# A change to a kernel

A Trainium2 kernel in raw Bass. Each change is traced through the code before it is run; then its result is given, and at the end why.

## The inputs

The reference program's inputs, by name, type and shape:

~~~text
x: float32 [6250, 256]
src: int32 [200000]
dst: int32 [200000]
edge_attr_128: float32 [200000, 128]
node_vec1: float32 [6250, 1]
node_vec1_n2: float32 [6250, 1]
L0_gnn_z_in: float32 [512, 256]
L0_gnn_z_out: float32 [512, 256]
L0_gnn_W_cent: float32 [1, 256]
L0_gnn_b_cent: float32 [256]
L0_gnn_W_vor: float32 [1, 256]
L0_gnn_b_vor: float32 [256]
L0_gnn_W_sum: float32 [128, 256]
L0_gnn_b_sum: float32 [256]
L0_ffn_router_w: float32 [8, 256]
L0_ffn_w1: float32 [8, 256, 256]
L0_ffn_b1: float32 [8, 256]
L0_ffn_w2: float32 [8, 256, 256]
L0_ffn_b2: float32 [8, 256]
L1_gnn_Wq: float32 [256, 256]
L1_gnn_bq: float32 [256]
L1_gnn_Wk: float32 [256, 256]
L1_gnn_bk: float32 [256]
L1_gnn_Wv: float32 [256, 256]
L1_gnn_bv: float32 [256]
L1_gnn_Wo: float32 [256, 256]
L1_gnn_bo: float32 [256]
L1_ffn_Wr: float32 [256, 8]
L1_ffn_br: float32 [8]
L1_ffn_W1: float32 [8, 256, 512]
L1_ffn_b1: float32 [8, 512]
L1_ffn_W2: float32 [8, 512, 256]
L1_ffn_b2: float32 [8, 256]
L1_ffn_gamma: float32 [256]
L1_ffn_beta: float32 [256]
~~~

## The kernel

This version passes the check below. Parts that the changes do not touch are left out, as marked.

~~~python
from contextlib import ExitStack
import concourse.bass as bass
from concourse import mybir
F32 = mybir.dt.float32
BF16 = mybir.dt.bfloat16
I32 = mybir.dt.int32
U32 = mybir.dt.uint32
ALU = mybir.AluOpType
ACT = mybir.ActivationFunctionType
AX = mybir.AxisListType
P = 128
N = 6250
E = 200000
D = 256
FE = 128
NB = -(-N // P)
LASTP = N - (NB - 1) * P
CB = 7
NC = NB // CB
CN = CB * P
HEADS = 8
HD = D // HEADS
HW = HD + 1
KW = D + HEADS * HW
SW = HEADS * HW + HEADS
# ... lines 26 to 30 left out
LP = 125
EC = E // LP
KC = 2048
KEYS = P * KC
NODE0 = 1000
SPARE = NB * P
PADBIT = 13
DUMMY = ((SPARE + NODE0) << 18) | (1 << PADBIT)
GB = 8
L1 = 1568
LH = L1 // 2
KH = KC // 2
B1 = L1 // GB
RING1 = 4
RING_OH = 12
PLACES = P * L1
SUMROWS = PLACES + P + 1
S = 4
L2 = 1712
RP = L2 // S
ROWS = P * RP
RB = 4
SB = RB * S
B2 = RP // RB
# ... lines 55 to 57 left out
STROWS = ROWS + P + 1
QROWS = ROWS + NB * P
PADS = 3
class Steps:
    def __init__(self, eng, sem):
        self.eng, self.sem, self.n = eng, sem, 0
# ... lines 64 to 68 left out
    def then(self, ins):
        self.add(ins)
        self.wait()
# ... lines 72 to 76 left out
def allocate(nc, ctx):
# ... lines 78 to 80 left out
    m.sem = lambda name: ctx.enter_context(nc.semaphore(name))
    m.sort_sems = [m.sem(name) for name in ("sort_steps", "sort_turned", "sort_halves")]
    m.bank = [ctx.enter_context(nc.psum_tensor(f"bank{k}", [P, 512], F32)) for k in range(8)]
# ... lines 84 to 88 left out
    m.flip = sb("flip", [P, 8])
    m.trash1 = sb("trash1", [P, 1])
    m.trash2 = sb("trash2", [P, 1])
    m.outdeg = sb("outdeg", [P, NB])
    m.has = sb("has", [P, NB])
    m.lastpos = sb("lastpos", [P, 2, NB], I32)
    m.hashalf = sb("hashalf", [P, 2, NB])
    m.lastrow = sb("lastrow", [P, NB], I32)
    m.firstrow = sb("firstrow", [P, NB], I32)
    m.zidx = sb("zidx", [P, 2, NB], I32)
    m.idx2 = sb("idx2", [P, L2], I32)
    m.padneg = sb("padneg", [P, L2])
# ... lines 101 to 103 left out
    m.q0idx = sb("q0idx", [P, 1], I32)
    m.big = sb("big", [P, 46400])
    return m
def cut(region, at, *dims, dt=None):
# ... lines 108 to 113 left out
    if dt is not None:
        v = v.bitcast(dt)
    names = "abcd"[:len(dims)]
    if len(dims) > 1:
# ... lines 118 to 127 stand in the diff
        self.done = self.base + self.final
        self.turn_done = self.turn0 + 7 * 2 * self.banks
        self.half_done = self.half0 + 7 * (self.banks + self.banks // 2)
    def flipped(self, j):
        return 1 + self.in_rows + sum(2 + self.bits + i for i in range(j)) + 1
    def turned(self, j):
        return self.flipped(j) + 1 + j
    def buf(self, n):
# ... lines 136 to 143 stand in the diff
    each = 2.5 * plan.width / KC
    def halves(x, d):
        return x.rearrange("p (g two d) -> p g two d", two=2, d=d)
    def step(d, mirrored):
        src, dst = halves(plan.buf(n), d), halves(plan.buf(n + 1), d)
        dve.wait_ge(s_step, plan.base + n)
        if mirrored:
            v.tensor_tensor(dst[:, :, 0, :], src[:, :, 0, :], src[:, :, 1, ::-1], ALU.min)
            v.tensor_tensor(dst[:, :, 1, :], src[:, :, 1, :], src[:, :, 0, ::-1], ALU.max).then_inc(s_step, 1)
# ... lines 153 to 159 stand in the diff
        d = 1 << (k - 1)
        step(d, d > 1)
        n += 1
        yield each
        while d > 1:
            d //= 2
            step(d, False)
            n += 1
# ... lines 168 to 174 stand in the diff
        d = 1 << j
        to = plan.buf(n + 1)
        for b in range(nb):
# ... lines 178 to 183 stand in the diff
        ins.then_inc(s_step, 1)
        n += 1
        yield 2 * each
        while d > 1:
            d //= 2
            step(d, False)
            n += 1
            yield each
        assert n == plan.turned(j)
# ... lines 193 to 198 stand in the diff
        ins.then_inc(s_step, 1)
        n += 1
        yield 2 * each
        d = pairs // 2
        while d >= 1:
            step(d, False)
            n += 1
            yield each
# ... lines 207 to 213 stand in the diff
        for b in range(plan.banks):
            for q in range(4 * b, 4 * b + 4):
                tr = pe.transpose(bank[b][:, (q % 4) * P:(q % 4 + 1) * P], x[:, q * P:(q + 1) * P], m.ident[:, :])
            tr.then_inc(s_turn, 1)
        x = plan.buf(plan.turned(j))
        pe.wait_ge(s_step, plan.base + plan.turned(j))
        for b in plan.order():
# ... lines 221 to 228 stand in the diff
            act.wait_ge(s_turn, plan.turn0 + 2 * nb * j + b + 1)
            upper = bank[b][:, :].rearrange("p (g two d) -> p g two d", two=2, d=d)[:, :, 1, :]
            nc.scalar.activation(half[:, b * 256:(b + 1) * 256].rearrange("p (g d) -> p g d", d=d), upper,
                                 ACT.Copy).then_inc(s_half, 1)
        for b in range(nb // 2):
            act.wait_ge(s_turn, plan.turn0 + 2 * nb * j + nb + 2 * b + 2)
            nc.scalar.activation(half[:, b * 512:(b + 1) * 512], bank[b + nb // 2][:, :], ACT.Copy).then_inc(s_half, 1)
def layout_first(m):
# ... lines 237 to 240 left out
    z.half, at = cut(m.big, at, 1024)
    z.src, at = cut(m.big, at, EC, dt=I32)
    z.dst, at = cut(m.big, at, EC, dt=I32)
    z.eid, at = cut(m.big, at, EC, dt=I32)
    z.t1, at = cut(m.big, at, LH + 1, dt=I32)
    z.idx1, at = cut(m.big, at, L1, dt=I32)
    z.goes1, at = cut(m.big, at, L1)
    z.last1, at = cut(m.big, at, 2, 3)
    z.prev1, at = cut(m.big, at, 1, dt=I32)
    z.pint, at = cut(m.big, at, 1, dt=I32)
    z.bits, at = cut(m.big, at, 8, dt=I32)
    z.rows, at = cut(m.big, at, RING1, GB, FE)
    z.zeros, at = cut(m.big, at, 1024)
    z.iota_jt, at = cut(m.big, at, P, GB, dt=BF16)
    z.zb, at = cut(m.big, at, P, dt=BF16)
    z.nlo, at = cut(m.big, at, EC, dt=BF16)
    z.nhi, at = cut(m.big, at, EC, dt=BF16)
# ... lines 258 to 265 left out
    z.saved, at = cut(m.big, at, FE)
# ... lines 267 to 269 left out
    z.nrow_i, at = cut(m.big, at, P, dt=I32)
    z.ends, at = cut(m.big, at, 3)
    z.offs, at = cut(m.big, at, 3)
    z.table, at = cut(m.big, at, 3, P, dt=I32)
    z.trash, at = cut(m.big, at, 2, P, dt=I32)
    z.node, at = cut(m.big, at, NB)
    z.turned, at = cut(m.big, at, 7, 64)
    z.tmp, at = cut(m.big, at, 2, NB)
    z.padk, at = cut(m.big, at, NB, dt=I32)
    z.t2, at = cut(m.big, at, L2 + 1, dt=I32)
    z.prev2, at = cut(m.big, at, 1, dt=I32)
    z.rown, at = cut(m.big, at, RP)
    z.rowi, at = cut(m.big, at, RP, dt=I32)
    z.tails = []
    for _half in range(2):
        q, at = tail_layout(m, at, FE)
# ... lines 286 to 288 left out
def onehot_layout(m, at):
    q = Mem()
    q.lo, at = cut(m.big, at, P, GB, dt=BF16)
    q.hi, at = cut(m.big, at, 64, GB, dt=BF16)
    return q, at
def make_keys(v, st, z, h, part):
    xi, yi = z.x[:, 0:KH].bitcast(I32), z.y[:, 0:KH].bitcast(I32)
# ... lines 296 to 299 left out
def read_places(v, st, z, h):
    own = slice(h * LH, (h + 1) * LH)
    st.then(v.tensor_scalar(z.idx1[:, own], z.t1[:, 0:LH], (1 << 18) - 1, None, ALU.bitwise_and))
    st.then(v.tensor_scalar(z.t1, z.t1, 18, None, ALU.logical_shift_right))
    st.add(v.tensor_tensor(z.goes1[:, h * LH + 1:(h + 1) * LH], z.t1[:, 1:LH], z.t1[:, 0:LH - 1], ALU.is_equal))
    st.then(v.tensor_scalar(z.prev1, z.prev1, 18, None, ALU.logical_shift_right))
    st.add(v.tensor_scalar(z.last1[:, h, 0:2], z.t1[:, LH - 1:LH + 1], float(-NODE0), None, ALU.add))
    st.then(v.tensor_scalar(z.last1[:, h, 2:3], z.prev1, float(-NODE0), None, ALU.add))
def load_places(q, t, z, h, s_loaded):
    at = h * P * KH
# ... lines 310 to 322 stand in the diff
    s_keys, s_t1 = sem("keys1_stored"), sem("keys1_loaded")
    with nc.Block() as block:
        @block.gpsimd
        def _(pool):
            st = Steps(pool, s_pc)
            st.add(pool.iota(z.eid, [[1, EC]], base=0, channel_multiplier=EC))
# ... lines 329 to 338 left out
            st.add(pool.iota(m.trash1[:, :], [[0, 1]], base=PLACES, channel_multiplier=1,
                             allow_small_or_imprecise_dtypes=True))
            st.add(pool.iota(m.trash2[:, :], [[0, 1]], base=ROWS, channel_multiplier=1,
                             allow_small_or_imprecise_dtypes=True))
            st.add(pool.iota(z.node, [[P, NB]], base=0, channel_multiplier=1, allow_small_or_imprecise_dtypes=True))
            st.add(pool.memset(z.zeros, 0.0))
            st.add(pool.memset(z.zb, 0.0))
            st.add(pool.memset(f.nodes, 0.0))
            st.add(pool.memset(z.trash[:, 0, :], PLACES + P))
            st.add(pool.memset(z.trash[:, 1, :], ROWS + P))
            st.wait()
            for k in range(GB):
# ... lines 351 to 353 left out
        def _(sp):
# ... lines 355 to 358 left out
            sp.wait_ge(s_step, plan.done)
            sp.dma_start(t["keys1"][0:P * KH].rearrange("(p k) -> p k", p=P),
                         plan.buf(plan.final).bitcast(I32)).then_inc(s_keys, 16)
            sp.wait_ge(s_keys, 16)
            load_places(sp, t, z, 0, s_t1)
            sp.wait_ge(s_in2, 16)
        @block.vector
        def _(dve):
# ... lines 367 to 371 left out
            st.add(v.memset(z.x[:, 0:KH].bitcast(I32), DUMMY))
            dve.wait_ge(s_pc, 2)
            for j in range(8):
                st.add(v.tensor_scalar(z.bits[:, j:j + 1], z.pint, j, 1, ALU.logical_shift_right, ALU.bitwise_and))
            st.wait()
            st.then(v.tensor_copy(m.flip[:, :], z.bits))
            st.then(v.tensor_scalar(m.flip[:, :], m.flip[:, :], -2.0, 1.0, ALU.mult, ALU.add))
            st.then(v.tensor_copy(z.half[:, 0:8], m.flip[:, :]))
            st.add(v.tensor_tensor(m.flip[:, 0:7], z.half[:, 0:7], z.half[:, 1:8], ALU.mult))
# ... lines 381 to 387 stand in the diff
        @block.tensor
        def _(pe):
            pe.wait_ge(s_cst, 1)
# ... lines 391 to 397 stand in the diff
    q = Tail()
    q.cont, at = cut(m.big, at, 1)
    q.same, at = cut(m.big, at, 1)
    q.rep, at = cut(m.big, at, 1)
    q.look, at = cut(m.big, at, 1, dt=I32)
    q.row_i, at = cut(m.big, at, 1, dt=I32)
    q.row_f, at = cut(m.big, at, 1)
    q.to, at = cut(m.big, at, 1)
    q.to_i, at = cut(m.big, at, 1, dt=I32)
# ... lines 407 to 409 left out
def tail_groups(dve, v, st, q, last, bank, s_need, s_turned, s_look, done=0):
# ... lines 411 to 414 left out
    st.then(v.scalar_tensor_tensor(out=q.rep, in0=q.same, scalar=0.5, in1=q.cont, op0=ALU.is_lt, op1=ALU.mult))
# ... lines 416 to 419 left out
def tail_places(dve, v, st, q, trash):
    st.then(v.tensor_copy(q.row_f, q.row_i))
    st.then(v.tensor_scalar(q.row_f, q.row_f, trash, None, ALU.subtract))
    st.then(v.tensor_tensor(q.row_f, q.row_f, q.rep, ALU.mult))
    st.then(v.tensor_tensor(q.to, q.row_f, trash, ALU.add))
# ... lines 425 to 431 stand in the diff
    s_oh, s_ohfree, s_hist = sem("count_onehots_ready"), sem("count_onehots_free"), sem("counts_ready")
    s_pre, s_offs, s_turn5 = sem("prefix_ends"), sem("prefix_offsets"), sem("prefix_turned")
    s_tab, s_tabst = sem("tables_ready"), sem("tables_stored")
# ... lines 435 to 445 stand in the diff
            for b in range(B1):
                r = b % RING1
                if b == B1 // 2:
                    pool.wait_ge(s_late, 1)
                if b >= RING1:
                    pool.wait_ge(s_st[r], 16 * (b // RING1))
                    pool.wait_ge(s_scan, GB * (b - RING1 + 1))
                for k in range(GB):
                    c = b * GB + k
                    pool.indirect_dma_start(out=z.rows[:, r, k, :], out_offset=None, in_=w["edge_attr_128"][:, :],
                                            in_offset=bass.IndirectOffsetOnAxis(ap=z.idx1[:, c:c + 1], axis=0)
                                            ).then_inc(s_g[r], 16)
            pool.wait_ge(s_tabst, 96)
            for h, q in enumerate(z.tails):
                pool.wait_ge(s_look, h + 1)
                pool.indirect_dma_start(out=q.row_i, out_offset=None, in_=t["lastpos"][h][:, :],
                                        in_offset=bass.IndirectOffsetOnAxis(ap=q.look, axis=0)).then_inc(s_found, 16)
            pool.wait_ge(s_found, 32)
            for r in range(RING1):
                pool.wait_ge(s_st[r], 16 * (B1 // RING1))
            pool.wait_ge(s_trash, 32)
            for q in z.tails:
                pool.indirect_dma_start(out=q.main, out_offset=None, in_=t["sums"][:, :],
                                        in_offset=bass.IndirectOffsetOnAxis(ap=q.row_i, axis=0)).then_inc(s_main, 16)
            pool.wait_ge(s_fix, 2)
            for h, q in enumerate(z.tails):
                pool.indirect_dma_start(out=t["sums"][:, :], out_offset=bass.IndirectOffsetOnAxis(ap=q.to_i, axis=0),
                                        in_=q.main, in_offset=None).then_inc(s_fixed, 16)
# ... lines 474 to 496 stand in the diff
            yield 0.2
            dve.wait_ge(s_lt1, 32)
            read_places(v, st, z, 1)
            v.memset(z.goes1[:, LH:LH + 1], 0.0).then_inc(s_late, 1)
            yield 4.0
            for k, index in enumerate((z.src, z.dst)):
                as_int = z.half.bitcast(I32)
                for lo in range(0, EC, 800):
# ... lines 505 to 511 left out
                for b in range(HB):
                    u = k * HB + b
                    r, col = u % RING_OH, slice(b * GB, (b + 1) * GB)
                    if u >= RING_OH:
                        dve.wait_ge(s_ohfree, u - RING_OH + 1)
                    v.tensor_tensor(z.onehots[r].lo, z.iota_jt, z.nlo[:, col].unsqueeze(1).to_broadcast([P, P, GB]), ALU.is_equal)
                    v.tensor_tensor(z.onehots[r].hi, z.iota_jt[:, 0:64, :], z.nhi[:, col].unsqueeze(1).to_broadcast([P, 64, GB]),
                                    ALU.is_equal).then_inc(s_oh, 1)
                    yield 1.9
            dve.wait_ge(s_ohfree, 2 * HB)
            dve.wait_ge(s_hist, 1)
            for k, counts in enumerate((bank[4][:, 0:64], bank[4][:, 64:128], bank[5][:, 0:64])):
# ... lines 524 to 529 left out
            for k in range(2):
                st.add(v.tensor_tensor_scan(z.cum[0:64, k], z.hist[0:64, k], z.zeros[0:64, 0:P], 0.0, ALU.add, ALU.add))
# ... lines 532 to 534 left out
            st.then(v.tensor_tensor_scan(z.cum[0:64, 2], z.nrow[0:64, :], z.zeros[0:64, 0:P], 0.0, ALU.add, ALU.add))
# ... lines 536 to 543 left out
            st.then(v.tensor_scalar(z.table[0:64], z.cum[0:64], -1.0, 0.0, ALU.add, ALU.max))
            v.tensor_scalar(z.table[0:64, 1], z.table[0:64, 1], float(P * LH), None, ALU.add).then_inc(s_tab, 1)
# ... lines 546 to 549 left out
            ind, cumr, rows = (z.turned[:, k, 0:NB] for k in (2, 5, 6))
            deg, cum = m.outdeg[:, :], z.turned[:, 3, 0:NB]
            pad, gap = z.tmp[:, 0, :], z.tmp[:, 1, :]
            st.add(v.tensor_tensor(deg, z.turned[:, 0, 0:NB], z.turned[:, 1, 0:NB], ALU.add))
            st.add(v.tensor_scalar(m.hashalf[:, :, :], z.turned[:, 0:2, 0:NB], 1.0, None, ALU.min))
            st.then(v.tensor_scalar(z.turned[:, 3:5, 0:NB], z.turned[:, 3:5, 0:NB], -1.0, 0.0, ALU.add, ALU.max))
            st.add(v.tensor_scalar(m.lastpos[:, 0, :], z.turned[:, 3, 0:NB], 0.0, None, ALU.add))
            st.add(v.tensor_scalar(m.lastpos[:, 1, :], z.turned[:, 4, 0:NB], float(P * LH), None, ALU.add))
            st.add(v.tensor_scalar(m.has[:, :], deg, 1.0, None, ALU.min))
            st.add(v.tensor_scalar(m.lastrow[:, :], cumr, -1.0, 0.0, ALU.add, ALU.max))
            st.add(v.tensor_scalar(m.zidx[:, 0, :], ind, float(DEG), None, ALU.min))
            st.add(v.tensor_scalar(m.zidx[:, 1, :], deg, float(DEG), None, ALU.min))
            st.add(v.scalar_tensor_tensor(out=pad, in0=rows, scalar=float(S), in1=deg, op0=ALU.mult, op1=ALU.subtract))
            st.then(v.tensor_tensor(cumr, cumr, rows, ALU.subtract))
            yield 2.5
            st.then(v.scalar_tensor_tensor(out=gap, in0=z.node, scalar=float(ROWS), in1=cumr, op0=ALU.add, op1=ALU.subtract))
            st.then(v.scalar_tensor_tensor(out=rows, in0=rows, scalar=0.5, in1=gap, op0=ALU.is_lt, op1=ALU.mult))
            st.then(v.tensor_tensor(m.firstrow[:, :], cumr, rows, ALU.add))
            st.then(v.tensor_scalar(gap, z.node, float(-SPARE), None, ALU.add))
            yield 1.0
            xi, yi = z.x.bitcast(I32), z.y.bitcast(I32)
            st.then(v.memset(xi, DUMMY))
            yield 1.5
            for lo in range(0, EC, 800):
# ... lines 574 to 577 left out
                st.then(v.tensor_tensor(xi[0:LP, part], yi[0:LP, part], z.dst[0:LP, part], ALU.bitwise_or))
                yield 1.2
            for k in range(PADS):
                st.then(v.scalar_tensor_tensor(out=cum, in0=pad, scalar=float(k) + 0.5, in1=gap, op0=ALU.is_gt, op1=ALU.mult))
                st.then(v.tensor_scalar(z.padk, cum, float(SPARE + NODE0), None, ALU.add))
# ... lines 583 to 589 stand in the diff
            yield 0.2
            dve.wait_ge(s_t2, 32)
            st.add(v.tensor_scalar(z.rowi, z.t2[:, 0:L2:S], 18, None, ALU.logical_shift_right))
            st.then(v.tensor_scalar(m.idx2[:, :], z.t2[:, 0:L2], (1 << PADBIT) - 1, None, ALU.bitwise_and))
            yield 1.5
# ... lines 595 to 598 left out
            st.add(v.tensor_scalar(m.q0idx[:, :], z.rown[:, 0:1], float(-NODE0), float(SPARE - 1), ALU.add, ALU.min))
            st.then(v.tensor_scalar(z.rowi[:, 0:1], z.t2[:, L2:L2 + 1], 18, None, ALU.logical_shift_right))
            st.add(v.tensor_scalar(m.last2[:, 1:2], z.rowi[:, 0:1], float(-NODE0), None, ALU.add))
            st.add(v.tensor_scalar(m.reset[:, :], m.goes[:, :], 1.0, BIG, ALU.subtract, ALU.mult))
            st.then(v.tensor_scalar(z.prev2, z.prev2, 18, None, ALU.logical_shift_right))
            st.add(v.tensor_scalar(m.last2[:, 2:3], z.prev2, float(-NODE0), None, ALU.add))
            yield 2.5
            st.then(v.tensor_scalar(z.t2[:, 0:L2], z.t2[:, 0:L2], PADBIT, 1, ALU.logical_shift_right, ALU.bitwise_and))
            yield 1.0
            st.then(v.tensor_scalar(m.padneg[:, :], z.t2[:, 0:L2], -BIG, None, ALU.mult))
            yield 1.0
            for h, q in enumerate(z.tails):
                tail_groups(dve, v, st, q, z.last1[:, h], bank[6], s_need, s_turned, s_look, h)
            v.tensor_copy(q.same, q.cont).then_inc(s_eq, 1)
            yield 3.0
        @block.vector
        def _(dve):
            v = nc.vector
# ... lines 617 to 622 stand in the diff
                    if cost is None:
                        return until
                    spent += cost
                return spent
            spent = spend(8.0, spent)
            for b in range(B1):
                r = b % RING1
# ... lines 630 to 642 stand in the diff
                pass
            dve.wait_ge(s_found, 32)
            for q in z.tails:
                tail_places(dve, v, st, q, m.trash1[:, :])
            dve.wait_ge(s_prod, 1)
            dve.wait_ge(s_main, 32)
            for h, q in enumerate(z.tails):
                v.tensor_tensor(q.main, q.main, bank[7][:, h * P:(h + 1) * P], ALU.add).then_inc(s_fix, 1)
        @block.tensor
        def _(pe):
            sort_tensor(pe, m, late, s_step, s_turn)
            for k in range(2):
                pe.matmul(bank[4 + k][:, :P], lhsT=z.zb, rhs=z.zb, start=True, stop=True, skip_group_check=True)
            for u in range(2 * HB):
                r, k = u % RING_OH, u // HB
                later = 64 * (u * 2 // HB) if k == 0 else 0
                pe.wait_ge(s_oh, u + 1)
                for j in range(GB):
# ... lines 661 to 663 left out
            pe.wait_ge(s_ohfree, 2 * HB)
# ... lines 665 to 673 left out
            for k, x in enumerate((z.cum[0:64, 0], z.cum[0:64, 1], z.cum[0:64, 2], z.nrow[0:64, :])):
                tr = pe.transpose(bank[7][:, k * 64:(k + 1) * 64], x, m.ident[0:64, 0:64])
            tr.then_inc(s_turn5, 1)
            sort_tensor(pe, m, plan, s_step, s_turn)
            for h, q in enumerate(z.tails):
# ... lines 679 to 710 stand in the diff
    for b in range(CB):
        st.add(v.bn_stats(stats[:, b, :], x[:, b, :]))
    st.wait()
    st.add(v.tensor_copy(rstd[:, 0, 0:1], stats[:, 0, 0:1]))
# ... lines 715 to 722 left out
class Banks:
    def __init__(self, banks):
        self.banks, self.n = banks, 0
    def next(self):
        self.n += 1
        return self.banks[(self.n - 1) % len(self.banks)]
def node_inputs(m):
# ... lines 730 to 740 left out
    f.nodes, at = cut(m.big, at, 2, NB)
# ... lines 742 to 745 left out
NODE_WORDS = 2 * 2 * NE * D + 6 * D + D + 4 * NE + 6 * D + 3 * D + 2 * NB + CB * D
def load_node_inputs(act, f, w):
    for k in range(2):
        put(act.dma_start(f.w1[:, k], w["L0_ffn_w1"].rearrange("e (k p) f -> p k e f", p=P)[:, k]), f.loaded)
        put(act.dma_start(f.w2[:, k], w["L0_ffn_w2"].rearrange("e (k p) f -> p k e f", p=P)[:, k]), f.loaded)
    loads = [
        (f.wqkv[:, :, 0], w["L1_gnn_Wq"].rearrange("(k p) f -> p k f", p=P)),
        (f.wqkv[:, :, 1], w["L1_gnn_Wk"].rearrange("(k p) f -> p k f", p=P)),
        (f.wqkv[:, :, 2], w["L1_gnn_Wv"].rearrange("(k p) f -> p k f", p=P)),
        (f.wsum, w["L0_gnn_W_sum"]),
        (f.rowc[:, 0], w["L0_gnn_W_cent"].to_broadcast([P, D])),
        (f.rowc[:, 1], w["L0_gnn_b_cent"].unsqueeze(0).to_broadcast([P, D])),
        (f.rowc[:, 2], w["L0_gnn_W_vor"].to_broadcast([P, D])),
        (f.rowc[:, 3], w["L0_gnn_b_vor"].unsqueeze(0).to_broadcast([P, D])),
        (f.rowc[:, 4], w["L0_gnn_b_sum"].unsqueeze(0).to_broadcast([P, D])),
        (f.rowc[:, 5], w["L1_gnn_bq"].unsqueeze(0).to_broadcast([P, D])),
        (f.bkv[:, 0:D], w["L1_gnn_bk"].unsqueeze(0).to_broadcast([P, D])),
        (f.bkv[:, D:2 * D], w["L1_gnn_bv"].unsqueeze(0).to_broadcast([P, D])),
        (f.b2[0:NE, :], w["L0_ffn_b2"]),
    ]
    for dst, src in loads:
        put(act.dma_start(dst, src), f.loaded)
    for e in range(NE):
        put(act.dma_start(f.b1[:, 2 * e:2 * e + 2], w["L0_ffn_b1"][e, :].rearrange("(k p) -> p k", p=P),
                          allow_slow_non_contiguous=True), f.loaded)
    for k in range(2):
        put(act.dma_start(f.router[:, k, :], w["L0_ffn_router_w"][:, k * P:(k + 1) * P].rearrange("e p -> p e"),
                          allow_slow_non_contiguous=True), f.loaded)
    for k, name in enumerate(("node_vec1_n2", "node_vec1")):
        put(act.dma_start(f.nodes[:, k, 0:NB - 1], w[name][0:(NB - 1) * P, :].rearrange("(b p) o -> p (b o)", p=P),
                          allow_slow_non_contiguous=True), f.loaded)
        put(act.dma_start(f.nodes[0:LASTP, k, NB - 1:NB], w[name][(NB - 1) * P:N, :]), f.loaded)
    put(act.dma_start(f.x0, w["x"][0:CN, :].rearrange("(b p) d -> p b d", p=P)), f.s_x[0])
def node_stage(nc, m, t, w, f):
    sem = m.sem
# ... lines 781 to 788 left out
    sg, at = cut(m.big, at, 2, CB, FE)
# ... lines 790 to 825 left out
    with nc.Block() as block:
# ... lines 827 to 853 left out
        def _(pool):
            def gather(c):
                for h in range(2):
                    for b in range(CB):
                        col = slice(c * CB + b, c * CB + b + 1)
                        pool.indirect_dma_start(out=sg[:, h, b, :], out_offset=None, in_=t["sums"][:, :],
                                                in_offset=bass.IndirectOffsetOnAxis(ap=m.lastpos[:, h, col], axis=0)
                                                ).then_inc(s["node_rows_gathered"], 16)
                for k, (table, z) in enumerate(((w["L0_gnn_z_in"], zin), (w["L0_gnn_z_out"], zout))):
                    for b in range(CB):
                        col = slice(c * CB + b, c * CB + b + 1)
                        pool.indirect_dma_start(out=z[:, b, :], out_offset=None, in_=table[:, :],
                                                in_offset=bass.IndirectOffsetOnAxis(ap=m.zidx[:, k, col], axis=0)
                                                ).then_inc(s["node_rows_gathered"], 16)
            def scatter(c):
                pool.wait_ge(s["kv_ready"], c + 1)
                for b in range(CB):
                    col = slice(c * CB + b, c * CB + b + 1)
                    pool.indirect_dma_start(out=t["qrow"][:, :], out_offset=bass.IndirectOffsetOnAxis(
# ... lines 873 to 883 left out
        def _(dve):
# ... lines 885 to 916 left out
            def mask_sums(c):
                dve.wait_ge(s["node_rows_gathered"], (c + 1) * 4 * CB * 16)
                for h in range(2):
                    st.add(v.tensor_tensor(sg[:, h], sg[:, h], m.hashalf[:, h, c * CB:(c + 1) * CB].unsqueeze(2).to_broadcast([P, CB, FE]),
# ... lines 921 to 969 left out
            def combine(c):
                own = comb[:, c % 2]
# ... lines 972 to 975 left out
                st.add(v.tensor_tensor(own, m.iota[:, None, 0:NE].to_broadcast([P, CB, NE]),
# ... lines 977 to 979 left out
                st.add(v.tensor_tensor(own, own, wts[:, 2].unsqueeze(2).to_broadcast([P, CB, NE]), ALU.mult))
                st.then(v.tensor_tensor(comb2, comb2, wts[:, 1].unsqueeze(2).to_broadcast([P, CB, NE]), ALU.mult))
                v.tensor_tensor(own, own, comb2, ALU.add).then_inc(s["combine_ready"], 1)
# ... lines 983 to 1025 left out
            for c in range(NC):
                before, after = c > 0, c + 1 < NC
                if before:
# ... lines 1029 to 1035 left out
                if before:
# ... lines 1037 to 1043 left out
                if before:
# ... lines 1045 to 1048 left out
                if before:
# ... lines 1050 to 1054 left out
                if before:
# ... lines 1056 to 1059 left out
                if before:
# ... lines 1061 to 1064 left out
                if before:
# ... lines 1066 to 1069 left out
                if before:
# ... lines 1071 to 1077 left out
        def _(pe):
# ... lines 1079 to 1178 left out
            for c in range(NC):
                before, after = c > 0, c + 1 < NC
# ... lines 1181 to 1184 left out
                if before:
                    turn_late(c - 1, (0, 1))
                if after:
                    sums = turn_sums(c + 1)
                expert(c, 1, ready)
                ready, coming = coming, hidden(c, 3)
                if before:
                    late = turn_late(c - 1, (2, 3))
                if after:
                    project_sums(sums)
                if before:
                    pe.wait_ge(s_ar, late)
# ... lines 1197 to 1199 left out
                if before:
# ... lines 1201 to 1204 left out
                if before:
# ... lines 1206 to 1210 left out
                if before:
# ... lines 1212 to 1216 left out
                if before:
# ... lines 1218 to 1222 left out
                if before:
# ... lines 1224 to 1232 left out
        def _(act):
# ... lines 1234 to 1242 left out
            def copy_turned(into, js):
                for j in js:
                    bank = filled()
                    n = len(pairs(j)) * P
                    a(into[:, :, 2 * j * P:2 * j * P + n], bank[:, :].rearrange("p (k n) -> p k n", k=2)[:, :, 0:n],
                      ACT.Copy).then_inc(s_ar, 1)
            def copy_sums():
                a(sgT[:, 0:512], filled()[:, :], ACT.Copy).then_inc(s_ar, 1)
                a(sgT[:, 512:CN], filled()[:, 0:CN - 512], ACT.Copy).then_inc(s_ar, 1)
            def copy_combine():
                a(combT[0:NE, 0:512], filled()[0:NE, :], ACT.Copy).then_inc(s_ar, 1)
                a(combT[0:NE, 512:CN], filled()[0:NE, 0:CN - 512], ACT.Copy).then_inc(s_ar, 1)
# ... lines 1255 to 1276 left out
            for c in range(NC):
                before, after = c > 0, c + 1 < NC
                gelu(1)
                if before:
# ... lines 1281 to 1284 left out
                if before:
# ... lines 1286 to 1289 left out
                if before:
# ... lines 1291 to 1308 left out
def attention(nc, m, t):
    sem, bank = m.sem, m.bank
# ... lines 1311 to 1316 left out
    breaks, at = cut(m.big, at, B2, HEADS, RB + 1, dt=BF16)
    links, at = cut(m.big, at, B2, HEADS, RB + 1, dt=BF16)
# ... lines 1319 to 1331 left out
    s_st = [sem(f"states_stored{r}") for r in range(RING2)]
# ... lines 1333 to 1354 left out
    end = state[:, (B2 - 1) % RING2, RB - 1, :]
    with nc.Block() as block:
        @block.gpsimd
        def _(pool):
            pool.indirect_dma_start(out=q0, out_offset=None, in_=t["qlin"][:, :],
                                    in_offset=bass.IndirectOffsetOnAxis(ap=m.q0idx[:, :], axis=0)).then_inc(s_q0, 16)
            for b in range(B2):
                r = b % RINGK
                for k in range(SB):
# ... lines 1364 to 1366 left out
                    pool.indirect_dma_start(out=kv[:, r, k, :], out_offset=None, in_=t["kv"][:, :],
                                            in_offset=bass.IndirectOffsetOnAxis(ap=m.idx2[:, c:c + 1], axis=0)
                                            ).then_inc(s_g[r], 16)
            pool.wait_ge(s_look, 1)
            pool.indirect_dma_start(out=q.row_i, out_offset=None, in_=t["lastrow"][:, :],
                                    in_offset=bass.IndirectOffsetOnAxis(ap=q.look, axis=0)).then_inc(s_found, 16)
            pool.wait_ge(s_found, 16)
            for r in range(RING2):
                pool.wait_ge(s_st[r], 16 * len(range(r, B2, RING2)))
            pool.indirect_dma_start(out=q.main, out_offset=None, in_=t["st"][:, :],
                                    in_offset=bass.IndirectOffsetOnAxis(ap=q.row_i, axis=0)).then_inc(s_main, 16)
            pool.wait_ge(s_fix, 1)
            pool.indirect_dma_start(out=t["st"][:, :], out_offset=bass.IndirectOffsetOnAxis(ap=q.to_i, axis=0),
# ... lines 1380 to 1382 left out
        def _(sp):
            q_from = t["qrow"][0:ROWS, :].rearrange("(p k) d -> p k d", p=P)
            st_to = t["st"][0:ROWS, :].rearrange("(p k) d -> p k d", p=P)
# ... lines 1386 to 1389 left out
            for b in range(B2):
                if b + RING2 < B2:
# ... lines 1392 to 1395 left out
                sp.dma_start(st_to[:, b * RB:(b + 1) * RB, :], state[:, b % RING2]).then_inc(s_st[b % RING2], 16)
        @block.vector
        def _(dve):
# ... lines 1399 to 1404 left out
            resets = m.reset[:, :].rearrange("p (b r) -> p b r", r=RB).unsqueeze(2).to_broadcast([P, B2, HEADS, RB])
# ... lines 1406 to 1415 left out
            def update(b):
                r = b % RING2
                dve.wait_ge(s_decay, b + 1)
                for i in range(RB):
                    own = state[:, r, i, 0:HEADS * HW]
                    dve.wait_ge(s_sum, b * RB + i + 1)
                    if i == 0:
                        if b >= RING2:
                            dve.wait_ge(s_st[r], 16 * (b // RING2))
                        up.then(v.tensor_tensor(own, tmp, weighted(i), ALU.add))
                        continue
                    ins = v.scalar_tensor_tensor(out=own, in0=state[:, r, i - 1, 0:HEADS * HW], scalar=m.goes[:, b * RB + i:b * RB + i + 1],
# ... lines 1428 to 1443 left out
            for b in range(B2):
# ... lines 1445 to 1453 left out
                own = score[:, h]
                sc.then(v.tensor_reduce(own, keys.rearrange("p c (h d) -> p c h d", d=HD), AX.X, ALU.add))
                sc.then(v.tensor_tensor(own, own, m.padneg[:, b * SB:(b + 1) * SB].unsqueeze(2).to_broadcast([P, SB, HEADS]), ALU.add))
                slots = own.rearrange("p (r j) h -> p r j h", j=S)
# ... lines 1458 to 1469 left out
                if b + 1 < B2:
# ... lines 1471 to 1478 left out
            update(B2 - 1)
# ... lines 1480 to 1486 left out
            mine = settled[:, (B2 - 1) % 2, :, RB]
# ... lines 1488 to 1497 left out
            own = q.main[:, 0:HEADS * HW]
            st.then(v.tensor_tensor(heads(own), heads(own), wtail[:, 1].unsqueeze(2).to_broadcast([P, HEADS, HW]), ALU.mult))
            dve.wait_ge(s_tprod, 1)
            v.tensor_tensor(own, own, bank[4][:, 0:HEADS * HW], ALU.add).then_inc(s_fix, 1)
        @block.tensor
        def _(pe):
# ... lines 1504 to 1507 left out
            for b in range(B2):
# ... lines 1509 to 1518 left out
            pe.wait_ge(s_upd, B2)
            for h in range(HEADS):
                tr = pe.transpose(bank[2 + h // 4][:, (h % 4) * P:(h % 4 + 1) * P],
                                  settled[:, (B2 - 1) % 2, h, RB:RB + 1].to_broadcast([P, P]), m.ident[:, :])
# ... lines 1523 to 1526 left out
        def _(act):
            a = nc.scalar.activation
            for b in range(B2):
# ... lines 1530 to 1535 left out
                if b >= RING2:
                    act.wait_ge(s_st[r], 16 * (b // RING2))
                a(state[:, r, :, HEADS * HW:SW], maxima(b, 1, RB), ACT.Copy).then_inc(s_peak, 1)
                if b + 1 < B2:
                    a(fresh[:, :, 0], settled[:, h, :, RB], ACT.Copy).then_inc(s_first, 1)
                before = state[:, (b - 1) % RING2, RB - 1, :]
# ... lines 1542 to 1546 left out
                for k in range(HEADS):
                    ins = a(tmp[:, k * HW:(k + 1) * HW], before[:, k * HW:(k + 1) * HW], ACT.Copy, scale=alpha[:, h, k:k + 1])
# ... lines 1549 to 1551 left out
def output_stage(nc, m, t, w, out):
    sem, bank = m.sem, m.bank
    x3, at = cut(m.big, 0, NC, CB, D)
    tT_all, at = cut(m.big, at, NC, 2, CN)
    rows, at = cut(m.big, at, 2, CB, SW)
# ... lines 1557 to 1569 left out
    sums, at = cut(m.big, at, 2, 2 * NC)
# ... lines 1571 to 1584 left out
    with nc.Block() as block:
        @block.gpsimd
        def _(pool):
            for c in range(NC):
                if c >= 2:
                    pool.wait_ge(s["attended"], c - 1)
                for b in range(CB):
                    col = slice(c * CB + b, c * CB + b + 1)
                    pool.indirect_dma_start(out=rows[:, c % 2, b, :], out_offset=None, in_=t["st"][:, :],
# ... lines 1594 to 1608 left out
        def _(dve):
# ... lines 1610 to 1613 left out
            def attended(c):
                own = rows[:, c % 2, :, 0:HEADS * HW].rearrange("p b (h w) -> p b h w", w=HW)
# ... lines 1616 to 1700 left out
        def _(act):
# ... lines 1702 to 1707 left out
            def copy_attended(c):
                for k in range(2):
                    for lo, hi in quads:
                        a(aT[:, k, lo * P:hi * P], filled()[:, 0:(hi - lo) * P], ACT.Copy).then_inc(s_ar, 1)
            def copy_tokens(c):
                for k in range(2):
                    for i, (lo, hi) in enumerate(quads):
# ... lines 1715 to 1718 left out
                        a(tT_all[:, c, k, lo * P:lo * P + n], bk[:, 0:n], ACT.Copy,
                          accum_out=sums[:, k, 2 * c + i:2 * c + i + 1]).then_inc(s_ar, 1)
# ... lines 1721 to 1789 left out
    with nc.Block() as block:
        @block.sync
        def _(sp):
            for e in range(2):
# ... lines 1794 to 1798 left out
                sp.dma_start(b1[:, e], w["L1_ffn_b1"][bass.ds(x, 1), :].rearrange("o (k p) -> p (o k)", p=P),
                             allow_slow_non_contiguous=True).then_inc(s["expert_weights"], 16)
                sp.dma_start(b2[0:1, e], w["L1_ffn_b2"][bass.ds(x, 1), :]).then_inc(s["expert_weights"], 16)
            for dst, name in ((gamma, "L1_ffn_gamma"), (beta, "L1_ffn_beta")):
                sp.dma_start(dst, w[name].unsqueeze(0).to_broadcast([P, D])).then_inc(s["expert_weights"], 16)
            for c in range(NC - 1):
                sp.wait_ge(s["y_ready"], c + 1)
                sp.dma_start(out[bass.ds(c * CN, CN), :].rearrange("(b p) d -> p b d", p=P), y).then_inc(s["y_stored"], 16)
# ... lines 1807 to 1946 left out
~~~

## The check

Each version is built for the chip and then run in the instruction-level simulator with its race detector on. The run must end, and the outputs must be finite and agree with the reference within bounds. A version can fail by a data race, a semaphore race, a deadlock, NaN or inf, wrong values, a read of memory that it has not written, or a refusal by the build. The simulator fills memory that was never written with NaN and refuses most reads of bytes that still belong to an earlier tile.

## Change 1, to the kernel above

~~~diff
--- before.py
+++ after.py
@@ -118,10 +118,11 @@
         v = v.rearrange(f"p ({' '.join(names)}) -> p {' '.join(names)}", **{n: d for n, d in zip(names, dims)})
     return v, at + words
 class SortPlan:
-    def __init__(self, bufs, bits, before=None):
+    def __init__(self, bufs, bits, places, before=None):
         self.bits, self.width = bits, 1 << bits
         self.base, self.turn0, self.half0 = (before.done, before.turn_done, before.half_done) if before else (0, 0, 0)
         self.bufs = [x[:, 0:self.width] for x in bufs]
+        self.places = places
         self.banks = self.width // 512
         self.in_rows = bits * (bits + 1) // 2
         self.final = 1 + self.in_rows + sum(2 + bits + j for j in range(7))
@@ -136,8 +137,8 @@
         return self.bufs[n % 2]
     def order(self):
         return [b + h for b in range(self.banks // 2) for h in (0, self.banks // 2)]
-def sort_vector(dve, v, m, plan, half, s_step, s_half):
-    bank = m.bank
+def sort_vector(dve, v, plan, flip, half, s_step, s_turn, s_half, copies):
+    bank = plan.places
     n = 0
     pairs, nb = plan.width // 2, plan.banks
     halves_per_level = nb + nb // 2
@@ -153,7 +154,7 @@
         else:
             v.tensor_tensor(dst[:, :, 0, :], src[:, :, 0, :], src[:, :, 1, :], ALU.min)
             v.tensor_tensor(dst[:, :, 1, :], src[:, :, 0, :], src[:, :, 1, :], ALU.max).then_inc(s_step, 1)
-    v.tensor_scalar(plan.buf(1), plan.buf(0), m.flip[:, 7:8], None, ALU.mult).then_inc(s_step, 1)
+    v.tensor_scalar(plan.buf(1), plan.buf(0), flip[:, 7:8], None, ALU.mult).then_inc(s_step, 1)
     n = 1
     yield each / 2
     for k in range(1, plan.bits + 1):
@@ -168,7 +169,7 @@
             yield each
     for j in range(7):
         dve.wait_ge(s_step, plan.base + n)
-        v.tensor_scalar(plan.buf(n + 1), plan.buf(n), m.flip[:, j:j + 1], None, ALU.mult).then_inc(s_step, 1)
+        v.tensor_scalar(plan.buf(n + 1), plan.buf(n), flip[:, j:j + 1], None, ALU.mult).then_inc(s_step, 1)
         n += 1
         assert n == plan.flipped(j)
         yield each / 2
@@ -178,6 +179,9 @@
             here = halves(bank[b][:, :], d)
             there = halves(to[:, b * 512:(b + 1) * 512], d)
             other = half[:, b * 256:(b + 1) * 256].rearrange("p (g d) -> p g d", d=d)
+            if copies:
+                dve.wait_ge(s_turn, plan.turn0 + 2 * nb * j + b + 1)
+                v.tensor_copy(other, here[:, :, 1, :]).then_inc(s_half, 1)
             dve.wait_ge(s_half, plan.half0 + halves_per_level * j + b + 1)
             v.tensor_tensor(there[:, :, 0, :], here[:, :, 0, :], other, ALU.min)
             ins = v.tensor_tensor(there[:, :, 1, :], here[:, :, 0, :], other, ALU.max)
@@ -193,6 +197,9 @@
         to = plan.buf(n + 1)
         for b in range(nb // 2):
             other = half[:, b * 512:(b + 1) * 512]
+            if copies:
+                dve.wait_ge(s_turn, plan.turn0 + 2 * nb * j + nb + 2 * b + 2)
+                v.tensor_copy(other, bank[b + nb // 2][:, :]).then_inc(s_half, 1)
             dve.wait_ge(s_half, plan.half0 + halves_per_level * j + nb + b + 1)
             v.tensor_tensor(to[:, b * 512:(b + 1) * 512], bank[b][:, :], other, ALU.min)
             ins = v.tensor_tensor(to[:, pairs + b * 512:pairs + (b + 1) * 512], bank[b][:, :], other, ALU.max)
@@ -207,7 +214,7 @@
             d //= 2
     assert n == plan.final
 def sort_tensor(pe, m, plan, s_step, s_turn):
-    bank = m.bank
+    bank = plan.places
     for j in range(7):
         x = plan.buf(plan.flipped(j))
         pe.wait_ge(s_step, plan.base + plan.flipped(j))
@@ -221,8 +228,8 @@
             for q in range(4 * b, 4 * b + 4):
                 tr = pe.transpose(bank[b][:, (q % 4) * P:(q % 4 + 1) * P], x[:, q * P:(q + 1) * P], m.ident[:, :])
             tr.then_inc(s_turn, 1)
-def sort_scalar(act, nc, m, plan, half, s_turn, s_half):
-    bank, nb = m.bank, plan.banks
+def sort_scalar(act, nc, plan, half, s_turn, s_half):
+    bank, nb = plan.places, plan.banks
     for j in range(7):
         d = 1 << j
         for b in range(nb):
@@ -310,13 +317,13 @@
     q.dma_start(z.t1, bass.AP(tensor=t["keys1"].tensor, offset=at, ap=[[LH, P], [1, LH + 1]])).then_inc(s_loaded, 16)
     q.dma_start(z.prev1[1:P, :], bass.AP(tensor=t["keys1"].tensor, offset=at + LH - 1, ap=[[LH, P - 1], [1, 1]]),
                 allow_slow_non_contiguous=True).then_inc(s_loaded, 16)
-def sort_plans(z):
-    early = SortPlan((z.x, z.y), 10)
-    late = SortPlan((z.x, z.y), 10, early)
-    return early, late, SortPlan((z.x, z.y), 11, late)
+def sort_plans(z, bank):
+    early = SortPlan((z.x, z.y), 10, bank[0:2])
+    late = SortPlan((z.x, z.y), 10, bank[0:2], early)
+    return early, late, SortPlan((z.x, z.y), 11, bank[0:2] + bank[4:6], late)
 def sort_edges_by_source(nc, m, t, w, z, f):
     sem = m.sem
-    plan, _late, _all = sort_plans(z)
+    plan, _late, _all = sort_plans(z, m.bank)
     s_pc, s_cst = sem("const_steps"), sem("consts_ready")
     s_set, s_in, s_in2, s_dve = sem("index_tiles_set"), sem("sources_loaded"), sem("destinations_loaded"), sem("key_steps")
     s_step, s_turn, s_half = m.sort_sems
@@ -381,7 +388,7 @@
             st.add(v.tensor_copy(m.flip[:, 7:8], z.half[:, 0:1]))
             dve.wait_ge(s_in, 16)
             make_keys(v, st, z, 0, slice(0, EC // 2))
-            for _cost in sort_vector(dve, v, m, plan, z.half, s_step, s_half):
+            for _cost in sort_vector(dve, v, plan, m.flip, z.half, s_step, s_turn, s_half, False):
                 pass
             dve.wait_ge(s_t1, 32)
             read_places(v, st, z, 0)
@@ -391,7 +398,7 @@
             sort_tensor(pe, m, plan, s_step, s_turn)
         @block.scalar
         def _(act):
-            sort_scalar(act, nc, m, plan, z.half, s_turn, s_half)
+            sort_scalar(act, nc, plan, z.half, s_turn, s_half)
 class Tail:
     pass
 def tail_layout(m, at, width):
@@ -425,7 +432,7 @@
     st.then(v.tensor_copy(q.to_i, q.to))
 def attribute_sums(nc, m, t, w, z, f):
     sem, bank = m.sem, m.bank
-    _early, late, plan = sort_plans(z)
+    _early, late, plan = sort_plans(z, m.bank)
     s_g = [sem(f"attributes_gathered{r}") for r in range(RING1)]
     s_st = [sem(f"sums_stored{r}") for r in range(RING1)]
     s_scan, s_dve = sem("sum_steps"), sem("shadow_steps")
@@ -435,11 +442,12 @@
     s_step, s_turn, s_half = m.sort_sems
     s_key, s_keys, s_t2 = sem("keys2_ready"), sem("keys2_stored"), sem("keys2_loaded")
     s_zero, s_trash = sem("query_rows_zeroed"), sem("spare_rows_zeroed")
+    s_copied = sem("sums_copied")
     s_lkey, s_lkeys, s_lt1, s_late = sem("late_keys_ready"), sem("late_keys_stored"), sem("late_keys_loaded"), sem("late_places_ready")
     s_need, s_turned, s_look = sem("tail_nodes_ready"), sem("tail_nodes_turned"), sem("tail_look_ready")
     s_found, s_eq, s_prod = sem("tail_rows_found"), sem("tail_groups_ready"), sem("tail_products")
     s_main, s_fix, s_fixed = sem("tail_rows_loaded"), sem("tail_rows_ready"), sem("tail_rows_stored")
-    HB = EC // GB
+    HB, GH = EC // GB, GB // 2
     with nc.Block() as block:
         @block.gpsimd
         def _(pool):
@@ -474,23 +482,31 @@
                 pool.wait_ge(s_fixed, 16 * (h + 1))
         @block.sync
         def _(sp):
-            into = t["sums"][0:PLACES, :].rearrange("(h p k) f -> p h k f", h=2, p=P)
-            qz = t["qrow"][0:ROWS, :].rearrange("(p k) d -> p (k d)", p=P)
             sp.dma_start(t["sums"][PLACES:SUMROWS, :].rearrange("(p k) f -> p (k f)", p=43), z.zeros[0:43, 0:3 * FE]).then_inc(s_trash, 16)
             sp.dma_start(t["st"][ROWS:STROWS, :].rearrange("(p k) f -> p (k f)", p=43), z.zeros[0:43, 0:3 * SW]).then_inc(s_trash, 16)
-            for b in range(B1):
-                sp.wait_ge(s_scan, GB * (b + 1) - 1)
-                c = b * GB % LH
-                sp.dma_start(into[:, b * GB // LH, c:c + GB, :], z.rows[:, b % RING1]).then_inc(s_st[b % RING1], 16)
-                if b < B2:
-                    sp.dma_start(qz[:, b * 1024:(b + 1) * 1024], z.zeros).then_inc(s_zero, 16)
-            sp.wait_ge(s_zero, 16 * B2)
+            load_node_inputs(sp, f, w)
+            sp.wait_ge(s_lkey, 1)
+            sp.dma_start(t["keys1"][P * KH:2 * P * KH].rearrange("(p k) -> p k", p=P),
+                         late.buf(late.final).bitcast(I32)).then_inc(s_lkeys, 16)
+            sp.wait_ge(s_lkeys, 16)
+            load_places(sp, t, z, 1, s_lt1)
+            sp.wait_ge(s_tab, 1)
+            for k, table in enumerate((t["lastpos"][0], t["lastpos"][1], t["lastrow"])):
+                sp.dma_start(table[0:SPARE, :].rearrange("(b p) o -> b (p o)", p=P), z.table[0:NB, k]).then_inc(s_tabst, 16)
+                sp.dma_start(table[SPARE:SPARE + P, :].rearrange("(b p) o -> b (p o)", p=P), z.trash[0:1, k // 2]).then_inc(s_tabst, 16)
+            sp.wait_ge(s_key, 1)
+            sp.dma_start(t["keys2"].rearrange("(p k) -> p k", p=P), plan.buf(plan.final).bitcast(I32)).then_inc(s_keys, 16)
+            sp.wait_ge(s_keys, 16)
+            sp.dma_start(z.t2, bass.AP(tensor=t["keys2"].tensor, offset=0, ap=[[L2, P], [1, L2 + 1]])).then_inc(s_t2, 16)
+            sp.dma_start(z.prev2[1:P, :], bass.AP(tensor=t["keys2"].tensor, offset=L2 - 1, ap=[[L2, P - 1], [1, 1]]),
+                         allow_slow_non_contiguous=True).then_inc(s_t2, 16)
+            sp.wait_ge(s_tabst, 96)
             sp.wait_ge(s_trash, 32)
         def shadow(dve, v, st):
             st.then(v.memset(z.x[:, 0:KH].bitcast(I32), DUMMY))
             make_keys(v, st, z, 1, slice(EC // 2, EC))
             yield 4.0
-            for cost in sort_vector(dve, v, m, late, z.half, s_step, s_half):
+            for cost in sort_vector(dve, v, late, m.flip, z.half, s_step, s_turn, s_half, True):
                 yield cost
             dve.wait_ge(s_step, late.done)
             v.memset(z.prev1, 0).then_inc(s_lkey, 1)
@@ -583,7 +599,7 @@
                 st.then(v.tensor_scalar(xi[:, EC + k * NB:EC + (k + 1) * NB], z.padk, 18, 1 << PADBIT,
                                         ALU.logical_shift_left, ALU.bitwise_or))
                 yield 0.9
-            for cost in sort_vector(dve, v, m, plan, z.half, s_step, s_half):
+            for cost in sort_vector(dve, v, plan, m.flip, z.half, s_step, s_turn, s_half, True):
                 yield cost
             dve.wait_ge(s_step, plan.done)
             v.memset(z.prev2, 0).then_inc(s_key, 1)
@@ -617,6 +633,8 @@
             scan, st = Steps(dve, s_scan), Steps(dve, s_dve)
             work = shadow(dve, v, st)
             spent = 0.0
+            def sum_of(k):
+                return bank[2 + k // GH][:, (k % GH) * FE:(k % GH + 1) * FE]
             def spend(until, spent):
                 while spent < until:
                     cost = next(work, None)
@@ -630,13 +648,15 @@
                 dve.wait_ge(s_g[r], 16 * GB * (b // RING1 + 1))
                 for k in range(GB):
                     c = b * GB + k
-                    if c == 0:
+                    if b and k % GH == 0:
+                        dve.wait_ge(s_copied, 2 * (b - 1) + k // GH + 1)
+                    own = sum_of(k)
+                    if c == LH:
+                        st.then(v.tensor_copy(z.saved, sum_of(GB - 1)))
+                    if c % LH == 0:
+                        scan.then(v.tensor_copy(own, z.rows[:, r, k, :]))
                         continue
-                    if c == LH:
-                        scan.then(v.tensor_copy(z.saved, z.rows[:, (r - 1) % RING1, GB - 1, :]))
-                        continue
-                    before = z.rows[:, r, k - 1, :] if k else z.rows[:, (r - 1) % RING1, GB - 1, :]
-                    scan.then(v.scalar_tensor_tensor(out=z.rows[:, r, k, :], in0=before, scalar=z.goes1[:, c:c + 1],
+                    scan.then(v.scalar_tensor_tensor(out=own, in0=sum_of((k - 1) % GB), scalar=z.goes1[:, c:c + 1],
                                                      in1=z.rows[:, r, k, :], op0=ALU.mult, op1=ALU.add))
                 spent = spend(8.0 + 8.6 * (b + 1), spent)
             for _cost in work:
@@ -679,32 +699,26 @@
                 pe.wait_ge(s_need, h + 1)
                 pe.transpose(bank[6][:, 0:P], q.eq, m.ident[:, :]).then_inc(s_turned, 1)
             pe.wait_ge(s_eq, 1)
-            pe.wait_ge(s_scan, GB * B1 - 1)
+            pe.wait_ge(s_copied, 2 * B1)
             ends = (z.saved, z.rows[:, (B1 - 1) % RING1, GB - 1, :])
             for h, q in enumerate(z.tails):
                 mm = pe.matmul(bank[7][:, h * P:(h + 1) * P], lhsT=q.eq, rhs=ends[h], start=True, stop=True, skip_group_check=True)
             mm.then_inc(s_prod, 1)
         @block.scalar
         def _(act):
-            load_node_inputs(act, f, w)
-            sort_scalar(act, nc, m, late, z.half, s_turn, s_half)
-            act.wait_ge(s_lkey, 1)
-            act.dma_start(t["keys1"][P * KH:2 * P * KH].rearrange("(p k) -> p k", p=P),
-                          late.buf(late.final).bitcast(I32)).then_inc(s_lkeys, 16)
-            act.wait_ge(s_lkeys, 16)
-            load_places(act, t, z, 1, s_lt1)
-            act.wait_ge(s_tab, 1)
-            for k, table in enumerate((t["lastpos"][0], t["lastpos"][1], t["lastrow"])):
-                act.dma_start(table[0:SPARE, :].rearrange("(b p) o -> b (p o)", p=P), z.table[0:NB, k]).then_inc(s_tabst, 16)
-                act.dma_start(table[SPARE:SPARE + P, :].rearrange("(b p) o -> b (p o)", p=P), z.trash[0:1, k // 2]).then_inc(s_tabst, 16)
-            sort_scalar(act, nc, m, plan, z.half, s_turn, s_half)
-            act.wait_ge(s_key, 1)
-            act.dma_start(t["keys2"].rearrange("(p k) -> p k", p=P), plan.buf(plan.final).bitcast(I32)).then_inc(s_keys, 16)
-            act.wait_ge(s_keys, 16)
-            act.dma_start(z.t2, bass.AP(tensor=t["keys2"].tensor, offset=0, ap=[[L2, P], [1, L2 + 1]])).then_inc(s_t2, 16)
-            act.dma_start(z.prev2[1:P, :], bass.AP(tensor=t["keys2"].tensor, offset=L2 - 1, ap=[[L2, P - 1], [1, 1]]),
-                          allow_slow_non_contiguous=True).then_inc(s_t2, 16)
-            act.wait_ge(s_tabst, 96)
+            into = t["sums"][0:PLACES, :].rearrange("(h p k) f -> p h k f", h=2, p=P)
+            qz = t["qrow"][0:ROWS, :].rearrange("(p k) d -> p (k d)", p=P)
+            for b in range(B1):
+                r, c = b % RING1, b * GB % LH
+                for k in range(2):
+                    act.wait_ge(s_scan, min(GB * b + GH * (k + 1) + 1, GB * B1))
+                    nc.scalar.activation(z.rows[:, r, GH * k:GH * (k + 1), :].rearrange("p k f -> p (k f)"), m.bank[2 + k][:, :],
+                                         ACT.Copy).then_inc(s_copied, 1)
+                act.wait_ge(s_copied, 2 * b + 2)
+                act.dma_start(into[:, b * GB // LH, c:c + GB, :], z.rows[:, r]).then_inc(s_st[r], 16)
+                if b < B2:
+                    act.dma_start(qz[:, b * 1024:(b + 1) * 1024], z.zeros).then_inc(s_zero, 16)
+            act.wait_ge(s_zero, 16 * B2)
 def put(dma, sem, amount=16):
     dma.then_inc(sem, amount)
 def row_norm(dve, act_sem, back_sem, st, v, m, x, out, stats, mv, rstd, want_act, want_back):
~~~

### Trace

1. Hunks, in order.
 - `SortPlan` gains `places`. `sort_vector` loses `m` and gains `flip`, `s_turn` and `copies`.
 - With `copies`, the vector engine itself copies the PSUM half into `half` and increments `s_half`.
 - `sort_tensor` and `sort_scalar` take banks from `plan.places`.
 - `sort_plans` gives banks 0,1 to early and late, and banks 0,1,4,5 to the 11-bit plan. The callers are adapted.
 - New semaphore `s_copied`; new constant `GH` = 4.
 - The sync queue gets `load_node_inputs`, the key stores and loads, and the tables.
 - The scan writes banks 2,3 through `sum_of` instead of `z.rows`. `z.saved` is copied from `sum_of(7)`.
 - The PE tail waits on `s_copied`.
 - The scalar engine copies banks 2,3 to `z.rows`, stores the sums and zeroes `qrow`.

2. Signatures. `m.bank` is a list, so `bank[0:2] + bank[4:6]` has four tensors. Width 2048 gives `banks` = 4 and width 1024 gives 2, which match. `sort_tensor` keeps `m` for `m.ident`. The printed body of `sort_vector` has `m` only in the replaced lines, and both flip uses read `flip`. All four kinds of call agree with the new parameters. Closed.

3. Does the self-copy keep the semaphore counts?
 - Late plan, nb = 2: per level the first loop adds 2 to `s_half` and the second adds 1. `halves_per_level` is 3, and `half_done` = `half0` + 21.
 - Final plan: 4 + 2 = 6 per level.
 - The scalar engine increments `s_half` only in the first block. `sort_scalar` is gone from `attribute_sums`, so each wait there has one source of increments.
 - Turn waits: first loop `turn0 + 2*nb*j + b + 1`. Second loop for nb = 4, b = 0: base + 4 + 2. `order()` yields 0,2,1,3, so places 0 and 2 are turned by then. For b = 1, + 4 + 4 covers 1 and 3. These are the waits `sort_scalar` uses.

4. Is `half` overwritten while still read, or read before it is written?
 - The copy is followed by `dve.wait_ge(s_half, ...)` for its own increment, so the `min` reads settled data. The Trainium skill (VectorE page) warns that the drain does not secure a same-engine read after write; this wait does.
 - Overwrite: within the first loop the 256-word pieces are distinct, 4 × 256 = 1024. The second loop uses 2 × 512. Between the loops comes a step's `dve.wait_ge(s_step, plan.base + n)` for the last `ins`, or the PE turn that waits for `turned(j)`. Even at j = 0, where no step lies between, the second loop's copy waits on `s_turn`, which PE raises only after `s_step` reaches `turned(0)`. Earlier readers precede that `ins` on a strict FIFO engine. Closed.

5. PSUM hazards in the sort. PE may write place 1 while the vector engine copies place 0: different banks. In the second turn the vector engine starts on places 0,2 while PE writes 1,3 (banks 1 and 5): disjoint. PE rewrites a place only after the `s_step` value of the reading loop. Each new `tensor_copy` has one PSUM input and an fp32 SBUF output, which is legal.

6. Do banks 4,5 still hold counts when the final plan uses them? PE runs histograms, prefix work and the bank 7 transposes, then `sort_tensor(pe, m, plan, ...)`, which waits for `plan.base + plan.flipped(0)`. The vector engine reaches that value only after it has passed the `counts` loop over banks 4 and 5 and built keys. The matmuls there are complete by `s_hist`. Closed. Lines 665 to 673 are left out, so their banks cannot be listed; printed uses in `attribute_sums` outside the sort, the scan and its scalar copy are banks 4 to 7.

7. Scan counts. Each c now gives exactly one `scan.then`, c = 0 and c = 784 included; the saved copy goes to `st`. The total is 8 × 196 = 1568 = `GB * B1`, the cap in `min(...)`. The former total was 1567, hence the old `- 1` in the two removed waits. The pool wait `GB * (b - RING1 + 1)` for b = 4 is 8: block 0 is fully scanned. Its companion `s_st[0] >= 16` covers copy and store.

8. Banks 2,3 by hand.
 - b = 0: scans 1 to 4 fill bank 2. Scan 5 reads `sum_of(3)` in bank 2 and writes bank 3. The scalar engine waits for 0 + 4 + 1 = 5, then reads bank 2. The vector engine now reads and writes bank 3 only.
 - b = 1, k = 0 waits `s_copied` >= 1, so bank 2 is drained. Scan 9 reads bank 3 `sum_of(7)` and writes bank 2. The scalar engine's second half waits for 9, then reads bank 3 while scans 10 to 12 stay in bank 2.
 - k = 4 waits `s_copied` >= 2, then scan 13 reads bank 2 and writes bank 3. The first half of b = 1 waits for 13.
 - Last, b = 195: first half waits 1565; second half waits min(1569, 1568) = 1568, and no later scan reads bank 3.
 No bank is touched by both engines at once. Every `scan.then` also waits for completion, so the carry is settled.

9. The middle, c = 784, b = 98, k = 0. The wait is `s_copied` >= 2·97 + 1 = 195. The saved copy reads bank 3. Could the scalar engine be reading bank 3 too? Its copy of block 97's second half waits for 8·97 + 9 = 785, and scan 785 is the `tensor_copy(own, ...)` issued after `st.then`. So it cannot start yet. Bank 3 still holds c = 783, since k = 4 of block 98 has not run. Values equal the old `z.saved`.

10. `z.rows` ownership. The scalar engine writes `z.rows[:, r, 0:4]` after scan 8b+5, when gathered rows 0 to 3 have been consumed, and 4:8 after 8b+9. Scans 8b+6 to 8b+8 read rows 5 to 7 while rows 0 to 3 are written: disjoint. The store waits `s_copied` >= 2b + 2 before it is issued. A new gather waits `s_st[r]`. One semaphore per ring slot has one store in flight, as the DMA page of the Trainium skill asks. Shapes: 4 × 128 = 512 columns on both sides of the activation. `scalar_tensor_tensor` has one PSUM input (in0), with in1 and the scalar in SBUF.

11. Deadlock? Could the scalar engine's wait for scan 8b+9 block the vector engine? The vector engine needs only `2b + 1` for that scan, which the first copy gives. Shadow work waits on PE, the sync queue and its own engine, none of which waits on `s_copied` except the PE tail. The sync queue waits `s_lkey`, `s_tab` and `s_key`, raised by the shadow in that order. Pool's `s_late` at b = 98 comes from the shadow; after block 97 its budget is 8 + 8.6·98 = 850.8. The late sort has 55 row steps and 49 plus 21 column steps at 1.25, with 7 × (0.625 + 2.5 + 2.5) extra, about 200. It is reached well before.

12. Moved DMAs. `load_node_inputs(sp, ...)` still starts before the sort stage's outputs are needed, with the same destinations and semaphores; `f.nodes` was memset in the earlier block. `z.t1` and `z.prev1` loads still follow `s_lkeys`. `z.table` is read after `s_tab`. Final waits 96, 32 and 16 × 107 survive, each on the issuing queue.

13. Tail. PE waits `s_copied` >= 392. That implies scan 1568, hence `z.saved`, and the final copy into `z.rows[:, 3, 7]`. Bank 7 was read as turned tables long before. `Pool` waits `s_st[r]` >= 784 for the sums: 196 / 4 = 49 stores each. Closed.

14. Weighing. No fault was found in the printed lines. The riskiest new access is the scalar read of banks 2,3 beside the scan. It is closed by the `+ 1` in `GB * b + GH * (k + 1) + 1` and by `dve.wait_ge(s_copied, 2 * (b - 1) + k // GH + 1)`. The residual risk is an unseen use of banks 2 or 3, or the semaphore total. The forecast is a pass.

Verdict before the run: it passes the check (chance of passing: 88 in 100).

### Result

The version passed the check. It also gave the right result on a Trainium2 chip.

## Why change 1 passed

A near version failed with a data race:

~~~text
PsumBankConflict: PSUM bank conflict (core 0): Activation READ(bank2) and the earlier DVE READ(bank2) both use PSUM bank 2, partitions 0-31, and nothing orders them: the earlier instruction is DVE instruction #370 and engine Activation is only synchronized with DVE instructions through #369.
[cut]
~~~

From that version to this one:

~~~diff
--- before.py
+++ after.py
@@ -712,5 +712,5 @@
                 r, c = b % RING1, b * GB % LH
                 for k in range(2):
-                    act.wait_ge(s_scan, GB * b + GH * (k + 1))
+                    act.wait_ge(s_scan, min(GB * b + GH * (k + 1) + 1, GB * B1))
                     nc.scalar.activation(z.rows[:, r, GH * k:GH * (k + 1), :].rearrange("p k f -> p (k f)"), m.bank[2 + k][:, :],
                                          ACT.Copy).then_inc(s_copied, 1)
~~~

The tightest place is the hand-over of banks 2 and 3 between the scan and the scalar copy. The scan carries its sum in PSUM: `in0=sum_of((k - 1) % GB)` makes scan 8b+5, which writes bank 3, still read bank 2. Except at c = 0 and c = `LH`, scan 8b+1 likewise reads bank 3.

The passing line waits `min(GB * b + GH * (k + 1) + 1, GB * B1)`. The scalar engine therefore reads bank 2 only after scan 8b+5, and bank 3 only after scan 8b+9. The last wait is capped at 1568, because no scan follows it. In the other direction, `dve.wait_ge(s_copied, 2 * (b - 1) + k // GH + 1)` keeps the vector engine from writing a bank again until the copy of its former sums is done.

The near version lacked the `+ 1`. Its message names a scalar read of bank 2 and an earlier vector read of bank 2, with synchronisation only one vector instruction short. That matches the carry read of the fifth scan in a block, one past the wait of `GB * b + GH`; the exact trip is likely, since the message prints no source line.

The rule comes from the message and the Trainium skill's PSUM page: two engines on one bank and quadrant collide, read against read included. The `+ 1` adds no cycle: scan 8b+5 needs only the copies of block b-1, and scan 8b+9 needs in addition only the first copy of block b.

The trace in hindsight. The forecast was right. Step 8 decided it: it named scan 5's read of `sum_of(3)` in bank 2 and the scalar wait of 5.

Step 11 has two false statements. "49 plus 21 column steps": nine steps after the second loop in each of seven levels give 63, plus 21, so the late sort costs about 214, still far below 850.8. "none of which waits on `s_copied` except the PE tail": the vector engine's scan waits on it too; the order holds because each such wait needs only earlier scans.

Step 6 rested on left-out lines for the increment of `s_hist` and for other bank uses. The simulator pass settles those doubts for the checker, and the given chip result agrees.

To carry over. When a running sum moves into two PSUM banks that another engine drains, count the carry read at each bank switch: something must order the drain and that read, and here the drain waits for the first operation in the next bank as well, capped at the last one.
